# A change to a kernel

A Trainium2 kernel in raw Bass. Each change is traced through the code before it is run; then its result is given, and at the end why.

## The inputs

From the reference program:

~~~python
kernel_name = 'mk_xattn_seq_d2_seqx_r4_8f3493'
~~~

The reference program's inputs, by name, type and shape:

~~~text
x: float32 [2, 1024, 256]
ctx_768: float32 [2, 77, 192]
mask_BxS_bf0: bool [2, 1024]
mask_BxS2_bf0: bool [2, 77]
L0_xattn_ln1_g: float32 [256]
L0_xattn_ln1_b: float32 [256]
L0_xattn_ln2_g: float32 [256]
L0_xattn_ln2_b: float32 [256]
L0_xattn_ln3_g: float32 [256]
L0_xattn_ln3_b: float32 [256]
L0_xattn_sa_wq: float32 [256, 1024]
L0_xattn_sa_wk: float32 [256, 1024]
L0_xattn_sa_wv: float32 [256, 1024]
L0_xattn_sa_wo: float32 [1024, 256]
L0_xattn_sa_bo: float32 [256]
L0_xattn_ca_wq: float32 [256, 1024]
L0_xattn_ca_wk: float32 [192, 1024]
L0_xattn_ca_wv: float32 [192, 1024]
L0_xattn_ca_wo: float32 [1024, 256]
L0_xattn_ca_bo: float32 [256]
L0_xattn_ff_w1: float32 [256, 2048]
L0_xattn_ff_b1: float32 [2048]
L0_xattn_ff_w2: float32 [1024, 256]
L0_xattn_ff_b2: float32 [256]
L1_xattn_ln1_w: float32 [256]
L1_xattn_ln1_b: float32 [256]
L1_xattn_qkv_w: float32 [256, 768]
L1_xattn_qkv_b: float32 [768]
L1_xattn_proj_w: float32 [256, 256]
L1_xattn_proj_b: float32 [256]
L1_xattn_ln2_w: float32 [256]
L1_xattn_ln2_b: float32 [256]
L1_xattn_q_w: float32 [256, 256]
L1_xattn_q_b: float32 [256]
L1_xattn_k_w: float32 [192, 256]
L1_xattn_k_b: float32 [256]
L1_xattn_v_w: float32 [192, 256]
L1_xattn_v_b: float32 [256]
L1_xattn_out_w: float32 [256, 256]
L1_xattn_out_b: float32 [256]
L1_xattn_ln3_w: float32 [256]
L1_xattn_ln3_b: float32 [256]
L1_xattn_mlp1_w: float32 [256, 1024]
L1_xattn_mlp1_b: float32 [1024]
L1_xattn_mlp2_w: float32 [1024, 256]
L1_xattn_mlp2_b: float32 [256]
~~~

## The kernel

This version passes the check below. Parts that the changes do not touch are left out, as marked.

~~~python
from contextlib import ExitStack
import concourse.bass as bass
from concourse import mybir
F32 = mybir.dt.float32
F32R = mybir.dt.float32r
BF16 = mybir.dt.bfloat16
U8 = mybir.dt.uint8
ALU = mybir.AluOpType
ACT = mybir.ActivationFunctionType
AX = mybir.AxisListType
P = 128
B, T, D = 2, 1024, 256
TC, DC = 77, 192
NT = B * T
TT = NT // P
KD = D // P
KC, CW = 2, DC // 2
HEADS = 16
# ... lines 19 to 22 left out
HALF = 512
DMA = 16
QT = T // P
def fetch_early(sp, prefetch):
    for dst, src, sem in prefetch:
        sp.dma_start(dst, src).then_inc(sem, DMA)
# ... lines 29 to 39 left out
    def __init__(self, sem, n=0):
        self.sem, self.n = sem, n
# ... lines 42 to 46 left out
def thin_attention(nc, name, ctx, hT, ident, key_low, causal_rows, w):
    G, dh, SLOT = 4, 16, 64
    NG = HEADS // G
    NI = NG * B
    KT = T // P
    PAIRS = G // 2
    VW = dh + 2
    VALL = HEADS * VW + 16
    NPB = 3
    NBANK = 3
    SCALE = float(dh) ** -0.5
# ... lines 58 to 71 left out
    top = [
        [(0, 0, 128), (4, 512, 128)], [(1, 0, 256), (5, 512, 256)], [(2, 0, 384)], [(6, 512, 384)], [(3, 0, 512)],
        [(7, 512, 512)], [(4, 0, 512)], [(5, 0, 512)], [(6, 0, 512)], [(7, 0, 512)],
    ]
# ... lines 76 to 108 left out
        slot, drained, free, last = {}, {}, {}, {}
# ... lines 110 to 126 left out
    def unit(i, s):
        return i * NB + s
    def diagonals(i, s):
        return i * ND + sum(on_diagonal[:s + 1])
    def right(n, shape, dt=F32):
        return ctx.enter_context(nc.sbuf_tensor(f"{name}_{n}", shape, dt, side="right"))
    def sem(n):
        return ctx.enter_context(nc.semaphore(f"{name}_{n}"))
# ... lines 135 to 137 left out
    wqk, wv = right("wqk", [P, KD, NG, 2, G * dh]), right("wv", [P, KD, D])
# ... lines 139 to 144 left out
    rows = recip[:, 0:2 * P].rearrange("p (s n) -> p s n", s=2)
# ... lines 146 to 150 left out
    cleared = sem("cleared")
    zeroed, emptied, blanked = sem("zeroed"), sem("emptied"), sem("blanked")
# ... lines 153 to 161 left out
    exp_done = sem("exp_done")
# ... lines 163 to 169 left out
    scaled = sem("scaled")
# ... lines 171 to 205 left out
    def bank(i, item, k=0):
# ... lines 207 to 264 left out
        at = slice(item[1] * PW, (item[1] + 1) * PW)
# ... lines 266 to 278 left out
        at = slice(item[1] * PW, (item[1] + 1) * PW)
# ... lines 280 to 347 left out
    def invert(dve, i):
        dve.wait_ge(den_in, DMA * (i + 1))
        dve.reciprocal(den[:, i % 2, :], den[:, i % 2, :]).then_inc(inverted, 1)
# ... lines 351 to 376 left out
    def scale(pool, oT, i):
        g, b = divmod(i, B)
        pool.wait_ge(recip_in, DMA * G * (i + 1))
        dst = oT[:, g, b * T:(b + 1) * T]
        nc.gpsimd.tensor_tensor(dst, dst, recip[:], ALU.mult).then_inc(scaled, 1)
    def run(oT, w_out, prefetch):
        with ExitStack() as own:
            def sb(n, shape, dt=F32):
                return own.enter_context(nc.sbuf_tensor(f"{name}_{n}", shape, dt))
            def ps(n, shape):
                return own.enter_context(nc.psum_tensor(f"{name}_{n}", shape, F32))
# ... lines 388 to 506 left out
                    def exponent(i, s, r):
                        n = unit(i, s)
                        act.wait_ge(score_full, n * PAIRS + r + 1)
                        if n >= NPB:
                            act.wait_ge(pv_done, n - NPB + 1)
                        cols = sum(seg[2] for seg in bins[s])
                        nc.scalar.activation(p_buf[:, n % NPB, 2 * r:2 * r + 2, 0:cols], score_ps[r][:, :, 0:cols], ACT.Exp,
                                             scale=SCALE).then_inc(exp_done, 1)
                    def take(i, h):
                        g, b = divmod(i, B)
                        act.wait_ge(pv_done, unit(i, (LOWER, NB)[h]))
                        at = slice(b * T + h * HALF, b * T + (h + 1) * HALF)
                        nc.scalar.activation(oT[:, g, at], out_ps[:], ACT.Identity).then_inc(out_taken, 1)
# ... lines 520 to 532 left out
                def _(dve):
                    for i, item in late:
                        drain(dve, i, item)
                    for i in range(NI):
                        for s in range(NB):
                            for ahead, item in lanes[s]:
                                if i + ahead < NI:
                                    drain(dve, i + ahead, item)
                            if s == 5 and i >= 1:
                                invert(dve, i - 1)
# ... lines 543 to 613 left out
        def right(n, shape, dt=F32):
            return ctx.enter_context(nc.sbuf_tensor(f"{name}_{n}", shape, dt, side="right"))
        def sem(n):
            return ctx.enter_context(nc.semaphore(f"{name}_{n}"))
        self.nc, self.a, self.w, self.width = nc, a, w, width
        self.x, self.x_src, self.ln, self.lns = x, x_src, ln, lns
        self.hT, self.oT, self.wv = hT, oT, wv
        self.ident, self.ones, self.ctxT, self.key_low, self.ctx_low = ident, ones, ctxT, key_low, ctx_low
        self.wqk = right("wqk", [P, 2, KD, width])
        self.w_hi, self.w_lo = [right(n, [P, 2, KD, width], F32R) for n in ("w_hi", "w_lo")]
        self.h_hi, self.h_lo = [right(n, [P, KD, NT], F32R) for n in ("h_hi", "h_lo")]
# ... lines 625 to 635 left out
        self.v_full, self.v_made = sem("v_full"), sem("v_made")
# ... lines 637 to 640 left out
        self.step = Step(norm_sems["stat"].sem)
        self.ln_in, self.x_in = norm_sems["loaded"].sem, [s.sem for s in x_in]
        self.var_done, self.sd_done, self.normed, self.turn_full, self.h_done, self.h_high, self.h_low = (
            norm_sems[n].sem for n in ("var_done", "sd_done", "normed", "turn_full", "h_done", "h_high", "h_low"))
# ... lines 645 to 659 left out
        def rows(c):
            sp.dma_start(self.x[:, 4 * c:4 * c + 4, :], self.x_src[:, 4 * c:4 * c + 4, :]).then_inc(self.x_in[c], DMA)
        at = slice(0, self.width)
# ... lines 663 to 682 left out
        self.nc.gpsimd.affine_select(out=self.ident[:], in_=self.ident[:], compare_op=ALU.not_equal, fill=1.0, base=0,
                                     pattern=[[-1, P]], channel_multiplier=1).then_inc(self.made, 1)
# ... lines 685 to 690 left out
        u, step = g % 2, self.step
# ... lines 692 to 706 left out
        u, step = g % 2, self.step
# ... lines 708 to 768 left out
        at = slice(tile * P, (tile + 1) * P)
# ... lines 770 to 773 left out
        parts = [(hs[:, k, at], ws[:, k, :]) for k in range(KD)
                 for hs, ws in ((self.h_hi, self.v_hi), (self.h_hi, self.v_lo), (self.h_lo, self.v_hi))]
        for m, (hs, ws) in enumerate(parts):
# ... lines 777 to 814 left out
def wide_attention(nc, name, hT, ident, ones, first_w, oT, spare, prefetch=()):
    G, dh = 2, 64
    NG = HEADS // G
    KT = T // P
    HALVES = 2
    STEPS = HALVES * KT
    UNITS = STEPS // 2
    NPB = 4
# ... lines 823 to 825 left out
    SCALE = float(dh) ** -0.5
# ... lines 827 to 851 left out
    NV = 2 * TT
# ... lines 853 to 855 left out
    for table, base, counts in ((lanes_first, lanes_first, (2, 2, 2, 2, 1, 1, 0, 0)), (lanes_second, lanes, [1] * UNITS),
                                (lanes_third, lanes, [1] * UNITS)):
        for u, count in enumerate(counts):
# ... lines 859 to 915 left out
    def bank(item, k=0):
# ... lines 917 to 937 left out
        first = [item[0] for _, item in table].index("m") + 1
# ... lines 939 to 954 left out
        def sb(n, shape, dt=F32):
            return ctx.enter_context(nc.sbuf_tensor(f"{name}_{n}", shape, dt))
        def ps(n, shape):
            return ctx.enter_context(nc.psum_tensor(f"{name}_{n}", shape, F32))
        def sem(n):
            return ctx.enter_context(nc.semaphore(f"{name}_{n}"))
        q_hi, q_lo, k_hi, k_lo = [sb(n, [P, B, T], F32R) for n in ("q_hi", "q_lo", "k_hi", "k_lo")]
        h_hi, h_lo = first_w.h_hi, first_w.h_lo
# ... lines 963 to 981 left out
        v_full, v_made = first_w.v_full, first_w.v_made
# ... lines 983 to 990 left out
        exp_done = sem("exp_done")
# ... lines 992 to 996 left out
        scaled = sem("scaled")
# ... lines 998 to 1085 left out
                def turn(g, b, item):
                    pe.wait_ge(joined, lin(g, b, HALVES, item[1] + 1))
                    pe.transpose(front_ps[bank(item)][0:G * QH, 0:P], m_row[:].rearrange("p g t -> p (g t)"),
                                 ident[:]).then_inc(front_full, 1)
# ... lines 1090 to 1208 left out
                def exponent(g, b, s):
                    if not (is_first(g, b) and s < NPB):
                        act.wait_ge(pv_done, lin(g, b, STEPS, s - NPB + 1))
                        act.wait_ge(added, lin(g, b, NADD, sums(s - NPB) if s >= NPB else sums(s + STEPS - NPB) - NADD))
                    act.wait_ge(score_full, lin(g, b, TILES, (s + 1) * G))
                    nc.scalar.activation(p_buf[:, s % NPB], score_ps[s % len(score_ps)][:], ACT.Exp,
                                         scale=SCALE).then_inc(exp_done, G)
# ... lines 1216 to 1223 left out
                def take(g, b, h):
                    act.wait_ge(pv_done, lin(g, b, STEPS, KT * (h + 1)))
                    nc.scalar.activation(out_cols(g, b, h), out_ps[:], ACT.Identity).then_inc(out_taken, 1)
# ... lines 1227 to 1344 left out
                def invert(g, b, h, piece):
                    if piece == 0:
                        dve.wait_ge(den_taken, lin(g, b, HALVES, h + 1))
                    at = slice(piece * PIECE, (piece + 1) * PIECE)
                    dve.reciprocal(recip[:, h, at], recip[:, h, at]).then_inc(inverted, 1)
# ... lines 1350 to 1454 left out
def cross_attention(nc, name, cfg, hT, ctxT, ident, kv, w, oT, prefetch=()):
    dh, biased = cfg["dh"], cfg["biased"]
    wide = dh == 64
    HR = P // dh
    QG = HEADS // HR
    PAIRS, CH = HEADS // 2, NT // HALF
    VW = 64 if wide else 32
    UNITS = PAIRS * CH
    PQ = 1 if wide else HR // 2
    TQ = HALF // P
    U = 2 * TQ
    SCALE = float(dh) ** -0.5
    DA = HEADS * dh
    VC = min(DA, HALF)
    NV = B * DA // VC
    NS = 4
    KVB = 3
    O_LAG, T_LAG, D_LAG, C_LAG = (2, 1, 1, 3) if wide else (3, 2, 2, 4)
    def pair(n):
        return n % PAIRS
    def chunk(n):
        return n // PAIRS
    def batch(n):
        return chunk(n) * HALF // T
    def group(n):
        return pair(n) * 2 // HR
    def v_needed(n):
        return pair(n) * 2 * dh // VC * B + batch(n) + 1
    PACK = 1 if wide else 2
# ... lines 1484 to 1487 left out
        first = pair(n) // PACK * 2 * PACK % HR + pair(n) % PACK
# ... lines 1489 to 1491 left out
    with ExitStack() as ctx:
        def sb(n, shape, dt=F32):
            return ctx.enter_context(nc.sbuf_tensor(f"{name}_{n}", shape, dt))
        def ps(n, shape):
            return ctx.enter_context(nc.psum_tensor(f"{name}_{n}", shape, F32))
        def sem(n):
            return ctx.enter_context(nc.semaphore(f"{name}_{n}"))
        wk, wv, wq, bk, bv, bq = (kv.get(n) for n in ("wk", "wv", "wq", "bk", "bv", "bq"))
        w_in, w_count = kv["sem"], kv["count"]
        keys = sb("keys", [P, QG, HR, B, TC])
        v_all = sb("v_all", [P, PAIRS, B, 2, VW])
        k_sb = sb("k_sb", [P, 2, B, TC])
        own = sb("own", [P, HR])
        q_sb = sb("q_sb", [P, 2, HALF])
        s_sb = sb("s_sb", [P, NS, U, TC])
        top = sb("top", [P, 2, U])
        total = sb("total", [P, 2, U])
        inv = sb("inv", [P, 2, U])
        probs = sb("probs", [P, 2, U, P])
        turned = sb("turned", [P, 2, 2, HALF])
        if wide:
            wq_hi, wq_lo = [sb(n, [P, KD, DA], F32R) for n in ("wq_hi", "wq_lo")]
            h_hi, h_lo = [sb(n, [P, 2, KD, HALF], F32R) for n in ("h_hi", "h_lo")]
            wq_high, wq_split, h_high, h_split = sem("wq_high"), sem("wq_split"), sem("h_high"), sem("h_split")
        q_ps = ps("q_ps", [P, HALF])
        s_ps = [ps(f"s_ps{i}", [P, 2, HALF]) for i in range(2)]
        t_ps = ps("t_ps", [P, 2, HALF])
        o_ps = ps("o_ps", [P, HALF])
        kv_bank = [t_ps[:, 0, :], t_ps[:, 1, :], o_ps[:]]
        made, cleared, zeroed = sem("made"), sem("cleared"), sem("zeroed")
        k_full, k_out, k_set = sem("k_full"), sem("k_out"), sem("k_set")
        v_full, v_set = sem("v_full"), sem("v_set")
        q_full, q_done = sem("q_full"), sem("q_done")
        s_full, s_taken = sem("s_full"), sem("s_taken")
        topped, shifted = sem("topped"), sem("shifted")
        exp_done = sem("exp_done")
        total_done, inv_done = sem("total_done"), sem("inv_done")
        scaled = sem("scaled")
        t_full, t_done = sem("t_full"), sem("t_done")
        o_full, o_done = sem("o_full"), sem("o_done")
        def scores(n):
            return s_ps[n % 2][:, :, 0:TQ * TC].rearrange("p h (u k) -> p h u k", u=TQ)
# ... lines 1534 to 1540 left out
        def rows(c):
            return slice(c * HALF, (c + 1) * HALF)
        def coming_rows(n):
            c, at = divmod(n - 1, PAIRS)
            return c + 1 if wide and at == 0 and 2 <= c + 1 < CH else None
        def slots(step):
            for n in range(UNITS + C_LAG):
                step(n)
        def unit(n):
            return 0 <= n < UNITS
        with nc.Block() as block:
            @block.sync
            def _(sp):
                with nc.allow_non_contiguous_dma("small vectors"):
                    fetch_early(sp, prefetch)
# ... lines 1556 to 1563 left out
                def keys_of(g):
                    bank_free(g)
                    for k in range(KC):
                        mm = pe.matmul(kv_bank[g % KVB][:, 0:B * TC].rearrange("p (b t) -> p b t", b=B),
                                       wk[0:CW, k, g * P:(g + 1) * P], ctxT[0:CW, :, k, 0:TC],
                                       start=(k == 0), stop=(k == KC - 1))
                    mm.then_inc(k_full, 1)
                def values_of(i):
                    b, c = i % B, i // B
                    bank_free(QG + i)
                    for k in range(KC):
                        mm = pe.matmul(kv_bank[(QG + i) % KVB][0:TC, 0:VC], ctxT[0:CW, b, k, 0:TC],
                                       wv[0:CW, k, c * VC:(c + 1) * VC], start=(k == 0), stop=(k == KC - 1))
                    mm.then_inc(v_full, 1)
# ... lines 1578 to 1644 left out
                def slot(n):
                    if n:
                        score(n)
                    query(n + 1)
                    weighted(n - O_LAG)
                    turn(n - T_LAG)
# ... lines 1651 to 1653 left out
                def keys_of(g):
                    act.wait_ge(k_full, g + 1)
                    if g >= 2:
                        act.wait_ge(k_set, B * (g - 1))
                    nc.scalar.activation(k_sb[:, g % 2], kv_bank[g % KVB][:, 0:B * TC].rearrange("p (b t) -> p b t", b=B),
                                         ACT.Identity, bias=bk[:, g:g + 1] if biased else 0.0).then_inc(k_out, 1)
# ... lines 1660 to 1668 left out
                def exponent(n):
                    if not unit(n):
                        return
                    act.wait_ge(shifted if biased else s_taken, n + 1)
                    e = s_sb[:, n % NS]
                    nc.scalar.activation(e, e, ACT.Exp, scale=SCALE).then_inc(exp_done, 1)
                def evict(n):
                    if not unit(n):
                        return
                    act.wait_ge(t_full, n + 1)
                    if n >= 2:
                        act.wait_ge(o_full, n - 1)
                    nc.scalar.activation(turned[:, n % 2], t_ps[:], ACT.Identity).then_inc(t_done, 1)
                def weights_high(p):
                    nc.scalar.activation(wq_hi[:, :, part(p)], wq[:, :, part(p)], ACT.Identity).then_inc(wq_high, 1)
                def rows_high(c):
                    if c >= 2:
                        act.wait_ge(q_full, PAIRS * (c - 1))
                    nc.scalar.activation(h_hi[:, c % 2], hT[:, :, rows(c)], ACT.Identity).then_inc(h_high, 1)
# ... lines 1688 to 1712 left out
            def _(dve):
                def keys_of(g):
                    dve.wait_ge(k_out, g + 1)
                    for b in range(B):
                        dve.tensor_tensor(keys[:, g, :, b, :], k_sb[:, g % 2, b, :].unsqueeze(1).to_broadcast((P, HR, TC)),
                                          own[:].unsqueeze(2).to_broadcast((P, HR, TC)), ALU.mult).then_inc(k_set, 1)
                def values_of(i):
# ... lines 1720 to 1726 left out
                    src = kv_bank[(QG + i) % KVB][0:TC, 0:VC].rearrange("p (m j e d) -> p m j e d", j=2, e=PACK, d=dh)
# ... lines 1728 to 1732 left out
                def take(n):
# ... lines 1734 to 1755 left out
                def invert(n):
# ... lines 1757 to 1767 left out
                def copy(n):
# ... lines 1769 to 1772 left out
                    if wide:
                        dve.tensor_copy(oT[:, pair(n), at], o_ps[:]).then_inc(o_done, 1)
                    else:
                        of_four = pair(n) // PACK
                        r = slice(64 * (of_four % 2), 64 * (of_four % 2) + 64)
                        dve.tensor_copy(oT[r, of_four // 2, at], o_ps[r, :]).then_inc(o_done, 1)
                def weights_low(p):
                    dve.wait_ge(wq_high, p + 1)
                    dve.tensor_tensor(wq_lo[:, :, part(p)], wq[:, :, part(p)], wq_hi[:, :, part(p)].bitcast(F32),
                                      ALU.subtract).then_inc(wq_split, 1)
                def rows_low(c):
                    dve.wait_ge(h_high, c + 1)
                    dve.tensor_tensor(h_lo[:, c % 2], hT[:, :, rows(c)], h_hi[:, c % 2].bitcast(F32),
                                      ALU.subtract).then_inc(h_split, 1)
                dve.wait_ge(w_in, DMA * w_count)
# ... lines 1788 to 1796 left out
                dve.wait_ge(cleared, 1)
# ... lines 1798 to 1803 left out
                def slot(n):
# ... lines 1805 to 1818 left out
            def _(pool):
                pool.memset(own[:], 1.0).then_inc(made, 1)
                pool.wait_ge(made, 1)
                nc.gpsimd.affine_select(out=own[:], in_=own[:], compare_op=ALU.is_ge, fill=0.0, base=0,
                                        pattern=[[-dh, HR]], channel_multiplier=1).then_inc(made, 1)
                pool.wait_ge(made, 2)
                nc.gpsimd.affine_select(out=own[:], in_=own[:], compare_op=ALU.is_ge, fill=0.0, base=dh - 1,
                                        pattern=[[dh, HR]], channel_multiplier=-1).then_inc(made, 1)
                pool.memset(v_all[:], 0.0).then_inc(cleared, 1)
                pool.memset(probs[:], 0.0).then_inc(zeroed, 1)
                pool.wait_ge(zeroed, 1)
                def shift(n):
                    if not biased or not unit(n):
                        return
                    e = s_sb[:, n % NS]
                    pool.wait_ge(topped, n + 1)
                    nc.gpsimd.tensor_tensor(e, e, top[:, n % 2, :].unsqueeze(2).to_broadcast((P, U, TC)),
                                            ALU.subtract).then_inc(shifted, 1)
                def scale(n):
                    if not unit(n):
                        return
                    pool.wait_ge(inv_done, n + 1)
                    if n >= 2:
                        pool.wait_ge(t_full, n - 1)
                    nc.gpsimd.tensor_tensor(probs[:, n % 2, :, 0:TC], s_sb[:, n % NS],
                                            inv[:, n % 2, :].unsqueeze(2).to_broadcast((P, U, TC)),
                                            ALU.mult).then_inc(scaled, 1)
                def slot(n):
# ... lines 1847 to 1852 stand in the diff
    return [(x[:, c * XCHUNK:(c + 1) * XCHUNK, :], src[:, c * XCHUNK:(c + 1) * XCHUNK, :], s.sem)
            for c, s in enumerate(sems)]
class Shared:
    def __init__(self, sem):
        self.sem, self.base = sem, 0
    def since(self, value):
        return self.base + value
    def advance(self, by):
        self.base += by
NORM_SEMS = ("loaded", "x_ready", "prod_full", "summed", "stat", "var_done", "sd_done", "normed", "turn_full",
             "h_done", "h_high", "h_low", "w_high", "w_low", "src_high", "src_low_even", "src_low_odd", "stored")
def project_norm(nc, shared, name, src, wts, loads, early, x, ln, hT, ident, out, prefetch=(), x_in=None, x_src=None,
                 beside=Beside(), split=None, parts=False, lag=1):
    groups, at = [], 0
    for size in [GROUP] * (TT // GROUP - 1) + [1] * GROUP:
        groups.append((at, size))
        at += size
    assert at == TT
    NG = len(groups)
    RING = 2 * GROUP
    group_of = [i for i, (first, size) in enumerate(groups) for _ in range(size)]
    NPROD = 3 if beside.n_banks else 4
    with ExitStack() as ctx:
        def sb(n, shape, dt=F32):
            return ctx.enter_context(nc.sbuf_tensor(f"{name}_{n}", shape, dt))
# ... lines 1878 to 1889 left out
        turned = [ctx.enter_context(nc.psum_tensor(f"{name}_turned{i}", [P, KD, GROUP * P], F32)) for i in range(2)]
# ... lines 1891 to 1903 left out
        h_high, h_low = shared["h_high"], shared["h_low"]
# ... lines 1905 to 1908 left out
        def chunk(i):
            first, size = groups[i]
            return (first + size - 1) // XCHUNK
        def tiles_of(i):
            return range(groups[i][0], sum(groups[i])) if GROUP <= groups[i][0] else ()
        def low_part(engine, j):
            at = slice(j * P, (j + 1) * P)
            engine.tensor_tensor(s_lo[:, j % RING], src[:, :, at], s_hi[:, j % RING].bitcast(F32),
                                 ALU.subtract).then_inc(src_low[j % 2].sem, 1)
# ... lines 1918 to 2010 left out
                def turn(i):
                    first, size = groups[i]
                    pe.wait_ge(normed.sem, normed.since(i + 1))
                    if i >= 2:
                        pe.wait_ge(h_done.sem, h_done.since(i - 1))
                    for k in range(KD):
                        for t in range(size):
                            mm = pe.transpose(turned[i % 2][:, k, t * P:(t + 1) * P],
                                              hn[:, i % 2, t, k * P:(k + 1) * P], ident[:])
                    mm.then_inc(turn_full.sem, 1)
# ... lines 2021 to 2173 left out
        self.h_hi, self.h_lo = h_hi, h_lo
        self.sync, self.scalar, self.vector = sync, scalar, vector
def hidden_layer(nc, name, ctx, w1, b1, gated):
# ... lines 2177 to 2180 left out
    def right(n, shape, dt=F32):
        return ctx.enter_context(nc.sbuf_tensor(f"{name}_{n}", shape, dt, side="right"))
    def sem(n):
        return ctx.enter_context(nc.semaphore(f"{name}_{n}"))
    h_hi, h_lo = [right(n, [P, KD, NT], F32R) for n in ("h_hi", "h_lo")]
# ... lines 2186 to 2223 left out
    def run(hid, prefetch):
        with ExitStack() as own:
# ... lines 2226 to 2229 left out
            with nc.Block() as block:
                @block.sync
                def _(sp):
                    with nc.allow_non_contiguous_dma("small vectors"):
                        fetch_early(sp, prefetch)
                    with sp.Fori(1, MT // 2, 1) as i:
                        for u in range(2):
                            sp.wait_ge(last, i * (2 * NC4) + (u - 1) * NC4)
                            load(sp, i * 2 + u, u)
                @block.tensor
                def _(pe):
                    def tile(i, u, _split):
                        mt = i * 2 + u
                        pe.wait_ge(w_split, mt + 1)
                        for c in range(NC4):
                            for n in range(NB):
# ... lines 2246 to 2250 left out
                                parts = [(ws[:, u, n, k, :], hs[:, k, at]) for k in range(KD)
# ... lines 2252 to 2273 left out
                def _(dve):
                    def tile(i, u, ahead):
# ... lines 2276 to 2280 left out
                        for c in range(NC4):
# ... lines 2282 to 2287 left out
                            dve.scalar_tensor_tensor(out=dst, in0=bank(u, c, 1)[:], scalar=bb[:, u, 1:2],
                                                     in1=gate[:, c, :], op0=ALU.add, op1=ALU.mult).then_inc(done, 1)
                    walk(dve, tile)
    return Split(h_hi, h_lo, sync_ahead, scalar_ahead, vector_ahead), run
def decoder_blocks(nc, a, out):
# ... lines 2293 to 2302 left out
    with ExitStack() as ctx, ExitStack() as thin_ctx:
        def keep(n, shape, dt=F32):
            return ctx.enter_context(nc.sbuf_tensor(n, shape, dt))
        def scoped(n, shape, dt=F32):
            return nc.sbuf_tensor(n, shape, dt)
        norm_sems = {n: Shared(ctx.enter_context(nc.semaphore(f"norm_{n}"))) for n in NORM_SEMS}
        norm_in = norm_sems["loaded"].sem
        kv_in = [ctx.enter_context(nc.semaphore(f"kv_in{i}")) for i in range(2)]
        ident, ones = keep("ident", [P, P]), keep("ones", [P, 64])
        ctxT = keep("ctxT", [P, B, KC, TC + 1])
# ... lines 2313 to 2315 left out
        hT = keep("hT", [P, KD, NT])
# ... lines 2317 to 2321 left out
            out.append((wts["bias"][:], row(bias).to_broadcast((P, D)), norm_in))
            return out + (ln_loads(*ln) if ln else [])
        x_in = [Shared(ctx.enter_context(nc.semaphore(f"x_in{c}"))) for c in range(TT // XCHUNK)]
        wide = {"G": 2, "dh": 64, "biased": False}
        NG = HEADS // 2
        with scoped("o0", [P, NG, NT]) as oT:
            with scoped("w_out0", [P, NG, D]) as w_out, scoped("bias_out0", [P, D]) as bias_out:
                first_ctx = ctx.enter_context(ExitStack())
                wv = w_out[:].rearrange("p g n -> p (g n)").rearrange("p (k n) -> p k n", k=KD)
                first_w = Opening(nc, "sa0", first_ctx, a, {n: by_rows(L0[f"sa_w{n}"]) for n in "qkv"}, 2 * 64, x, x_dram,
                                  (L0["ln1_g"], L0["ln1_b"]), lns, hT, oT, wv, ident, ones, ctxT, key_low, ctx_low,
                                  norm_sems, x_in)
                wts = {"w": w_out, "bias": bias_out, "ln": lns}
                loads = norm_loads(wts, [(w_out[:], by_rows(L0["sa_wo"]))], L0["sa_bo"], (L0["ln2_g"], L0["ln2_b"]))
                wide_attention(nc, "sa0", hT, ident, ones,
                               first_w, oT, x, loads)
                first_w.advance()
                first_ctx.close()
                with scoped("wk0", [P, KC, HEADS * 64]) as wk, scoped("wv0", [P, KC, HEADS * 64]) as wv, \
                        scoped("wq0", [P, KD, HEADS * 64]) as wq:
                    fetch_kv = [(wk[0:CW], by_rows(L0["ca_wk"], CW), kv_in[0]), (wv[0:CW], by_rows(L0["ca_wv"], CW), kv_in[0]),
                                (wq[:], by_rows(L0["ca_wq"]), kv_in[0])]
                    kv = {"wk": wk, "wv": wv, "wq": wq, "sem": kv_in[0], "count": len(fetch_kv)}
# ... lines 2345 to 2351 stand in the diff
                                 parts=True)
                    loads = norm_loads(wts, [(w_out[:], by_rows(L0["ff_w2"]))], L0["ff_b2"], (L1["ln1_w"], L1["ln1_b"]))
                    hidden(oT, loads)
                early, run, finish = thin_attention(nc, "sa1", thin_ctx, hT, ident, key_low, a["causal_rows"],
                                                    {"qkv": by_rows(L1["qkv_w"]), "bias": column(L1["qkv_b"]),
                                                     "bias_row": row(L1["qkv_b"])})
                project_norm(nc, norm_sems, "pf0", oT, wts, loads, True, x, True, hT, ident, None, beside=early)
        thin = {"G": 4, "dh": 16, "biased": True}
        NG = HEADS // 4
        with scoped("w_out1", [P, NG, D]) as w_out, scoped("bias_out1", [P, D]) as bias_out, \
                scoped("o1", [P, NG, NT]) as oT:
            wts = {"w": w_out, "bias": bias_out, "ln": lns}
            def padded(ap):
                v = ap.rearrange("(g j d) n -> j d g n", g=NG, j=4)
                return [(w_out[32 * j:32 * j + 16, :, :], v[j]) for j in range(4)]
            loads = norm_loads(wts, padded(L1["proj_w"]), L1["proj_b"], (L1["ln2_w"], L1["ln2_b"]))
            run(oT, w_out, loads)
            with scoped("wk1", [P, KC, D]) as wk, scoped("wv1", [P, KC, D]) as wv, \
                    scoped("bk1", [P, D // P]) as bk, scoped("bv1", [P, D]) as bv, \
                    scoped("wq1", [P, KD, D]) as wq, scoped("bq1", [P, D // P]) as bq:
                fetch_kv = [(wk[0:CW], by_rows(L1["k_w"], CW), kv_in[1]), (wv[0:CW], by_rows(L1["v_w"], CW), kv_in[1]),
                            (bk[:], L1["k_b"].rearrange("(g p) -> p g", p=P), kv_in[1]),
                            (bv[:], row(L1["v_b"]).to_broadcast((P, D)), kv_in[1]),
                            (wq[:], by_rows(L1["q_w"]), kv_in[1]),
                            (bq[:], L1["q_b"].rearrange("(g p) -> p g", p=P), kv_in[1])]
                kv = {"wk": wk, "wv": wv, "wq": wq, "bk": bk, "bv": bv, "bq": bq, "sem": kv_in[1], "count": len(fetch_kv)}
                project_norm(nc, norm_sems, "po1", oT, wts, loads, True, x, True, hT, ident, None, fetch_kv,
                             beside=finish(oT), lag=2)
                thin_ctx.close()
                loads = norm_loads(wts, [(w_out[:, 0:D // P, :], by_rows(L1["out_w"]))], L1["out_b"],
# ... lines 2382 to 2387 left out
            project_norm(nc, norm_sems, "pc1", oT[:, 0:D // P, :], wts, loads, True, x, True, hT, ident, None, split=split, lag=2)
        with scoped("w_out2", [P, 4 * D // P, D]) as w_out, scoped("bias_out2", [P, D]) as bias_out, \
                scoped("hid1", [P, 4 * D // P, NT]) as hid:
            wts = {"w": w_out, "bias": bias_out, "ln": lns}
            loads = norm_loads(wts, [(w_out[:], by_rows(L1["mlp2_w"]))], L1["mlp2_b"], None)
            hidden(hid, loads)
            ff_ctx.close()
            project_norm(nc, norm_sems, "pf1", hid, wts, loads, True, x, False, hT, ident, out_dram, parts=True)
def causal_rows():
    import numpy as np
    rows = np.zeros((64, 2, P), np.float32)
    rows[32, 0, :] = 1.0
    for r in range(-(-P // CAUSAL_STEP)):
        first = CAUSAL_STEP * r
# ... lines 2402 to 2406 left out
def kernel(**inputs):
# ... lines 2408 to 2416 left out
    rows = causal_rows()
    arrays["in_causal_rows"] = rows
    aps["causal_rows"] = nc.dram_tensor("in_causal_rows", rows.shape, F32, kind="ExternalInput").ap()
# ... lines 2420 to 2423 left out
~~~

## The check

Each version is built for the chip and then run in the instruction-level simulator with its race detector on. The run must end, and the outputs must be finite and agree with the reference within bounds. A version can fail by a data race, a semaphore race, a deadlock, NaN or inf, wrong values, a read of memory that it has not written, or a refusal by the build. The simulator fills memory that was never written with NaN and refuses most reads of bytes that still belong to an earlier tile. The race detector takes semaphore waits and drains, with what follows from them, as order. Queue order serves between TensorE's matmuls and transposes, except in the row-tile case below; on another engine it does not order a compute instruction's write after an earlier compute instruction's read, whatever the distance. It also counts as data races, when nothing orders them, two engines on one PSUM bank and 32-partition quadrant, reads included; two matmuls from different row tiles of one tiling mode into one bank and quadrant; and two Pool instructions in which different Q7 cores both read or both write the same 16 partitions, the cores being counted from each operand's start partition. A wait on an engine's compute instruction covers its earlier compute instructions. Most reads of SBUF or PSUM bytes last written under another tensor's name are refused, padding included.

## Change 1, to the kernel above

~~~diff
--- before.py
+++ after.py
@@ -1847,6 +1847,348 @@
                     scale(n - D_LAG)
                     shift(n)
                 slots(slot)
+def folded_attention(nc, name, hT, ctxT, ident, kv, oT, prefetch=()):
+    dh = 64
+    PAIRS = HEADS // 2
+    GH = HEADS // 2
+    GP = PAIRS // 2
+    CH, TQ = NT // HALF, HALF // P
+    UNITS = CH * 2 * TQ
+    PAIR = 2
+    KEYS, HK = GH * TC, GH * TC // 2
+    PK = 2 * TC
+    DA = HEADS * dh
+    VC = HALF
+    NV = B * DA // VC
+    NS = 4
+    T_LAG, O_LAG, C_LAG = 3, 4, 5
+    SCALE = float(dh) ** -0.5
+    def chunk(n):
+        return n // (2 * TQ)
+    def group(n):
+        return n // TQ % 2
+    def tile(n):
+        return n % TQ
+    def batch(n):
+        return chunk(n) * HALF // T
+    def unit(n):
+        return 0 <= n < UNITS
+    def coming_rows(n):
+        c, at = divmod(n, 2 * TQ)
+        return c + 1 if at == 2 and 2 <= c + 1 < CH else None
+    with ExitStack() as ctx:
+        def sb(n, shape, dt=F32):
+            return ctx.enter_context(nc.sbuf_tensor(f"{name}_{n}", shape, dt))
+        def ps(n, shape):
+            return ctx.enter_context(nc.psum_tensor(f"{name}_{n}", shape, F32))
+        def sem(n):
+            return ctx.enter_context(nc.semaphore(f"{name}_{n}"))
+        wk, wv, wq = kv["wk"], kv["wv"], kv["wq"]
+        w_in, w_count = kv["sem"], kv["count"]
+        m_hi, m_lo = [sb(n, [P, KD, B, HEADS * TC], F32R) for n in ("m_hi", "m_lo")]
+        h_hi, h_lo = [sb(n, [P, 2, KD, HALF], F32R) for n in ("h_hi", "h_lo")]
+        own = sb("own", [P, 2])
+        v_all = wq[:].rearrange("p k (r b j d) -> p (k r) b j d", b=B, j=2, d=dh)
+        s_sb = sb("s_sb", [P, NS, GH, TC])
+        top = sb("top", [P, 2, GH])
+        total = sb("total", [P, 2, GH])
+        inv = sb("inv", [P, 2, GH])
+        probs = wk[:].rearrange("p u (h t) -> p u h t", t=P)
+        turned = sb("turned", [P, 2, GH, PAIR, P])
+        s_ps = [ps(f"s_ps{i}", [P, 2, HALF]) for i in range(2)]
+        t_ps = ps("t_ps", [P, 2, HALF])
+        o_ps = ps("o_ps", [P, 2, HALF])
+        t_cols = t_ps[:].rearrange("p b n -> p (b n)")
+        o_cols = o_ps[:].rearrange("p b n -> p (b n)")
+        wq_turned = oT[:, :, (CH - 1) * HALF:(CH - 1) * HALF + D]
+        keys = oT[:, :, (CH - 2) * HALF:(CH - 2) * HALF + B * PK]
+        m_bank = [s_ps[0], s_ps[1], s_ps[0], s_ps[1], t_ps, o_ps, t_ps, o_ps]
+        v_bank = [t_ps[:, 0, :], t_ps[:, 1, :], o_ps[:, 0, :], o_ps[:, 1, :]]
+        own_made, cleared, zeroed = sem("own_made"), sem("cleared"), sem("zeroed")
+        wq_full, wq_set = sem("wq_full"), sem("wq_set")
+        k_full, k_set = sem("k_full"), sem("k_set")
+        m_full, m_high, m_split = sem("m_full"), sem("m_high"), sem("m_split")
+        h_high, h_split = sem("h_high"), sem("h_split")
+        v_full, v_set = sem("v_full"), sem("v_set")
+        s_full, s_taken = sem("s_full"), sem("s_taken")
+        topped, exp_done = sem("topped"), sem("exp_done")
+        total_done, inv_done = sem("total_done"), sem("inv_done")
+        scaled = sem("scaled")
+        t_full, t_done = sem("t_full"), sem("t_done")
+        o_full, o_done = sem("o_full"), sem("o_done")
+        def scores(n):
+            return s_ps[n % 2][:, :, 0:HK].rearrange("p h (u k) -> p h u k", k=TC)
+        def halves(ap):
+            return ap.rearrange("p (h u) k -> p h u k", h=2)
+        def rows(c):
+            return slice(c * HALF, (c + 1) * HALF)
+        def k_cols(p):
+            i = p % GP
+            return o_ps[:, i // 2, i % 2 * PK:i % 2 * PK + PK].rearrange("p (b t) -> p b t", b=B)
+        def m_cols(p):
+            return m_bank[p][:, :, 0:B * PK].rearrange("p k (b n) -> p k b n", b=B)
+        def m_part(ms, p):
+            return ms[:, :, :, p * PK:(p + 1) * PK]
+        def slots(step):
+            for n in range(UNITS + C_LAG + 1):
+                step(n)
+        with nc.Block() as block:
+            @block.sync
+            def _(sp):
+                with nc.allow_non_contiguous_dma("small vectors"):
+                    fetch_early(sp, prefetch)
+            @block.tensor
+            def _(pe):
+                def turn_weights(g):
+                    if g:
+                        pe.wait_ge(wq_set, g)
+                    for i in range(GP):
+                        for k in range(KD):
+                            at = (i * KD + k) * P
+                            mm = pe.transpose(t_cols[:, at:at + P], wq[:, k, (g * GP + i) * P:(g * GP + i + 1) * P], ident[:])
+                    mm.then_inc(wq_full, 1)
+                def keys_of(g):
+                    if g:
+                        pe.wait_ge(k_set, g * GP)
+                    for p in range(g * GP, (g + 1) * GP):
+                        for k in range(KC):
+                            mm = pe.matmul(k_cols(p), wk[0:CW, k, p * P:(p + 1) * P], ctxT[0:CW, :, k, 0:TC],
+                                           start=(k == 0), stop=(k == KC - 1))
+                        mm.then_inc(k_full, 1)
+                def fold(p):
+                    pe.wait_ge(wq_set, p // GP + 1)
+                    pe.wait_ge(k_set, 2 * GP if m_bank[p] is o_ps else p + 1)
+                    if p % GP >= 2:
+                        pe.wait_ge(m_split, p - 1)
+                    for k in range(KD):
+                        mm = pe.matmul(m_bank[p][:, k, 0:B * PK], wq_turned[:, p, k * P:(k + 1) * P], keys[:, p, :],
+                                       start=True, stop=True)
+                    mm.then_inc(m_full, 1)
+                def values_of(i):
+                    b, c = i % B, i // B
+                    pe.wait_ge(m_split, PAIRS - 1 if i < 2 else PAIRS)
+                    for k in range(KC):
+                        mm = pe.matmul(v_bank[i][0:TC, 0:VC], ctxT[0:CW, b, k, 0:TC],
+                                       wv[0:CW, k, c * VC:(c + 1) * VC], start=(k == 0), stop=(k == KC - 1))
+                    mm.then_inc(v_full, 1)
+                def score(n):
+                    if not unit(n):
+                        return
+                    c, g, b = chunk(n), group(n), batch(n)
+                    if tile(n) == 0:
+                        pe.wait_ge(h_split, c + 1)
+                        pe.wait_ge(m_split, (g + 1) * GP)
+                    if n >= 2:
+                        pe.wait_ge(s_taken, n - 1)
+                    at = slice(tile(n) * P, (tile(n) + 1) * P)
+                    parts = [(hs, ms, k) for k in range(KD) for hs, ms in ((h_hi, m_hi), (h_hi, m_lo), (h_lo, m_hi))]
+                    for i, (hs, ms, k) in enumerate(parts):
+                        for h in range(2):
+                            k0 = g * KEYS + h * HK
+                            mm = pe.matmul(s_ps[n % 2][:, h, 0:HK], hs[:, c % 2, k, at], ms[:, k, b, k0:k0 + HK],
+                                           start=(i == 0), stop=(i == len(parts) - 1))
+                    mm.then_inc(s_full, 1)
+                def turn(n):
+                    if not unit(n):
+                        return
+                    pe.wait_ge(scaled, n + 1)
+                    if n:
+                        pe.wait_ge(t_done, n)
+                    else:
+                        pe.wait_ge(v_set, 2)
+                    for h in range(GH):
+                        mm = pe.transpose(t_cols[:, h * P:(h + 1) * P], probs[:, n % 2, h, :], ident[:])
+                    mm.then_inc(t_full, 1)
+                def weighted(n):
+                    if not unit(n) or n % PAIR != PAIR - 1:
+                        return
+                    q = n // PAIR
+                    pe.wait_ge(t_done, n + 1)
+                    if q:
+                        pe.wait_ge(o_done, q)
+                    else:
+                        pe.wait_ge(v_set, NV)
+                    for p in range(GP):
+                        for j in range(2):
+                            mm = pe.matmul(o_cols[dh * j:dh * j + dh, p * PAIR * P:(p + 1) * PAIR * P],
+                                           v_all[:, group(n) * GP + p, batch(n), j, :],
+                                           turned[:, q % 2, 2 * p + j].rearrange("p u t -> p (u t)"),
+                                           start=True, stop=True, skip_group_check=True)
+                    mm.then_inc(o_full, 1)
+                pe.wait_ge(w_in, DMA * w_count)
+                turn_weights(0)
+                keys_of(0)
+                for p in range(GP):
+                    fold(p)
+                turn_weights(1)
+                keys_of(1)
+                score(0)
+                fold(GP)
+                score(1)
+                for p in range(GP + 1, PAIRS):
+                    fold(p)
+                for i in range(NV):
+                    values_of(i)
+                def slot(n):
+                    if n >= 2:
+                        score(n)
+                    turn(n - T_LAG)
+                    weighted(n - O_LAG)
+                slots(slot)
+            @block.scalar
+            def _(act):
+                def weights_turned(g):
+                    act.wait_ge(wq_full, g + 1)
+                    nc.scalar.activation(wq_turned[:, g * GP:(g + 1) * GP, :], t_cols.rearrange("p (i n) -> p i n", i=GP),
+                                         ACT.Identity).then_inc(wq_set, 1)
+                def folded_high(p):
+                    act.wait_ge(m_full, p + 1)
+                    nc.scalar.activation(m_part(m_hi, p), m_cols(p), ACT.Identity).then_inc(m_high, 1)
+                def rows_high(c):
+                    if c >= 2:
+                        act.wait_ge(s_full, 2 * TQ * (c - 1))
+                    nc.scalar.activation(h_hi[:, c % 2], hT[:, :, rows(c)], ACT.Identity).then_inc(h_high, 1)
+                def exponent(n):
+                    if not unit(n):
+                        return
+                    act.wait_ge(s_taken, n + 1)
+                    e = s_sb[:, n % NS]
+                    nc.scalar.activation(e, e, ACT.Exp, scale=SCALE).then_inc(exp_done, 1)
+                def evict(n):
+                    if not unit(n):
+                        return
+                    q = n // PAIR
+                    act.wait_ge(t_full, n + 1)
+                    if q >= 2:
+                        act.wait_ge(o_full, q - 1)
+                    nc.scalar.activation(turned[:, q % 2, :, n % PAIR, :], t_cols.rearrange("p (h t) -> p h t", t=P),
+                                         ACT.Identity).then_inc(t_done, 1)
+                def store(n):
+                    if not unit(n) or n % PAIR != PAIR - 1:
+                        return
+                    act.wait_ge(o_full, n // PAIR + 1)
+                    first = chunk(n) * HALF + (tile(n) - (PAIR - 1)) * P
+                    nc.scalar.activation(oT[:, group(n) * GP:(group(n) + 1) * GP, first:first + PAIR * P],
+                                         o_cols.rearrange("p (i n) -> p i n", i=GP), ACT.Identity).then_inc(o_done, 1)
+                act.wait_ge(w_in, DMA * w_count)
+                weights_turned(0)
+                rows_high(0)
+                for p in range(GP):
+                    folded_high(p)
+                weights_turned(1)
+                folded_high(GP)
+                exponent(0)
+                folded_high(GP + 1)
+                exponent(1)
+                for p in range(GP + 2, PAIRS):
+                    folded_high(p)
+                rows_high(1)
+                def slot(n):
+                    if n >= 3:
+                        exponent(n - 1)
+                    evict(n - T_LAG)
+                    store(n - C_LAG)
+                    if coming_rows(n) is not None:
+                        rows_high(coming_rows(n))
+                slots(slot)
+            @block.vector
+            def _(dve):
+                def keys_of(p):
+                    dve.wait_ge(k_full, p + 1)
+                    dve.tensor_tensor(keys[:, p, :].rearrange("p (b j t) -> p b j t", b=B, j=2),
+                                      k_cols(p).unsqueeze(2).to_broadcast((P, B, 2, TC)),
+                                      own[:].unsqueeze(1).unsqueeze(3).to_broadcast((P, B, 2, TC)), ALU.mult).then_inc(k_set, 1)
+                def folded_low(p):
+                    dve.wait_ge(m_high, p + 1)
+                    dve.tensor_tensor(m_part(m_lo, p), m_cols(p), m_part(m_hi, p).bitcast(F32),
+                                      ALU.subtract).then_inc(m_split, 1)
+                def rows_low(c):
+                    dve.wait_ge(h_high, c + 1)
+                    dve.tensor_tensor(h_lo[:, c % 2], hT[:, :, rows(c)], h_hi[:, c % 2].bitcast(F32),
+                                      ALU.subtract).then_inc(h_split, 1)
+                def values_of(i):
+                    b, c = i % B, i // B
+                    n_pairs = VC // dh // 2
+                    dve.wait_ge(v_full, i + 1)
+                    src = v_bank[i][0:TC, 0:VC].rearrange("p (r j d) -> p r j d", r=n_pairs, j=2)
+                    dve.tensor_copy(v_all[0:TC, c * n_pairs:(c + 1) * n_pairs, b, :, 0:dh], src).then_inc(v_set, 1)
+                def take(n):
+                    if not unit(n):
+                        return
+                    dve.wait_ge(s_full, n + 1)
+                    if n >= 2:
+                        dve.wait_ge(s_taken, n - 1)
+                    dve.tensor_reduce(top[:, n % 2, :].rearrange("p (h u) -> p h u", h=2), scores(n), AX.X,
+                                      ALU.max).then_inc(topped, 1)
+                    dve.wait_ge(topped, n + 1)
+                    if n >= NS:
+                        dve.wait_ge(scaled, n - NS + 1)
+                    dve.tensor_tensor(halves(s_sb[:, n % NS]), scores(n),
+                                      top[:, n % 2, :].rearrange("p (h u) -> p h u", h=2).unsqueeze(3).to_broadcast(
+                                          (P, 2, GH // 2, TC)), ALU.subtract).then_inc(s_taken, 1)
+                def invert(n):
+                    if not unit(n):
+                        return
+                    u = n % 2
+                    dve.wait_ge(exp_done, n + 1)
+                    if n >= 2:
+                        dve.wait_ge(inv_done, n - 1)
+                    dve.tensor_reduce(total[:, u, :], s_sb[:, n % NS], AX.X, ALU.add).then_inc(total_done, 1)
+                    dve.wait_ge(total_done, n + 1)
+                    if n >= 2:
+                        dve.wait_ge(scaled, n - 1)
+                    dve.reciprocal(inv[:, u, :], total[:, u, :]).then_inc(inv_done, 1)
+                dve.wait_ge(w_in, DMA * w_count)
+                dve.wait_ge(own_made, 3)
+                for p in range(GP):
+                    keys_of(p)
+                rows_low(0)
+                for p in range(GP):
+                    folded_low(p)
+                for p in range(GP, PAIRS):
+                    keys_of(p)
+                take(0)
+                folded_low(GP)
+                take(1)
+                folded_low(GP + 1)
+                invert(0)
+                folded_low(GP + 2)
+                folded_low(GP + 3)
+                dve.wait_ge(cleared, 1)
+                for i in range(NV):
+                    values_of(i)
+                rows_low(1)
+                def slot(n):
+                    if n >= 2:
+                        take(n)
+                        invert(n - 1)
+                    if coming_rows(n) is not None:
+                        rows_low(coming_rows(n))
+                slots(slot)
+            @block.gpsimd
+            def _(pool):
+                pool.memset(own[:], 1.0).then_inc(own_made, 1)
+                pool.wait_ge(own_made, 1)
+                nc.gpsimd.affine_select(out=own[:], in_=own[:], compare_op=ALU.is_ge, fill=0.0, base=0,
+                                        pattern=[[-dh, 2]], channel_multiplier=1).then_inc(own_made, 1)
+                pool.wait_ge(own_made, 2)
+                nc.gpsimd.affine_select(out=own[:], in_=own[:], compare_op=ALU.is_ge, fill=0.0, base=dh - 1,
+                                        pattern=[[dh, 2]], channel_multiplier=-1).then_inc(own_made, 1)
+                pool.wait_ge(wq_full, 2)
+                pool.memset(wq[:], 0.0).then_inc(cleared, 1)
+                pool.wait_ge(k_full, PAIRS)
+                pool.memset(wk[:], 0.0).then_inc(zeroed, 1)
+                pool.wait_ge(zeroed, 1)
+                def scale(n):
+                    if not unit(n):
+                        return
+                    pool.wait_ge(inv_done, n + 1)
+                    if n >= 2:
+                        pool.wait_ge(t_full, n - 1)
+                    nc.gpsimd.tensor_tensor(probs[:, n % 2, :, 0:TC], s_sb[:, n % NS],
+                                            inv[:, n % 2, :].unsqueeze(2).to_broadcast((P, GH, TC)),
+                                            ALU.mult).then_inc(scaled, 1)
+                slots(scale)
 GROUP = 2
 XCHUNK = 4
 def x_loads(x, src, sems):
@@ -2345,7 +2687,7 @@
                     project_norm(nc, norm_sems, "po0", oT, wts, loads, True, x, True, hT, ident, None, fetch_kv, x_in, x_dram,
                                  parts=True)
                     loads = norm_loads(wts, [(w_out[:], by_rows(L0["ca_wo"]))], L0["ca_bo"], (L0["ln3_g"], L0["ln3_b"]))
-                    cross_attention(nc, "ca0", wide, hT, ctxT, ident, kv, {}, oT, loads)
+                    folded_attention(nc, "ca0", hT, ctxT, ident, kv, oT, loads)
                 with ExitStack() as ff_ctx:
                     split, hidden = hidden_layer(nc, "ff0", ff_ctx, by_rows(L0["ff_w1"]), column(L0["ff_b1"]), True)
                     project_norm(nc, norm_sems, "pc0", oT, wts, loads, True, x, True, hT, ident, None, split=split,
~~~

### Trace

1. The diff, hunk by hunk.
 - Hunk 1 adds `folded_attention`. SBUF: `m_hi`, `m_lo`, `h_hi`, `h_lo`, `own`, `s_sb`, `top`, `total`, `inv`, `turned`. Views: `v_all` over `wq`, `probs` over `wk`, `wq_turned` and `keys` over `oT`. PSUM: `s_ps` twice, `t_ps`, `o_ps`, two banks each.
 - Its PE prologue transposes weights (`wq_full`, `wq_set`), makes keys in `o_ps` (`k_full`, `k_set`), folds (`m_full`, `m_high`, `m_split`) and makes values (`v_full`, `v_set`).
 - Its steady loop covers `score`, `take`, `exponent`, `invert`, `scale`, `turn`, `evict`, `weighted` and `store`.
 - Hunk 2 swaps the `cross_attention` call for `folded_attention(nc, "ca0", hT, ctxT, ident, kv, oT, loads)`.

2. Space. New bytes per partition: `m_hi` and `m_lo` 2·2·2·1232·4 = 39424; `h_hi` and `h_lo` 16384; `s_sb` 4·8·77·4 = 9856; `turned` 2·8·2·128·4 = 16384; small tiles about 200. The total is near 82250. The replaced wide function held `keys` 9856, `v_all` 8192, `k_sb` 1232, `q_sb` 4096, `s_sb` 9856, `probs` 8192, `turned` 8192, and 32768 for the high and low splits, about 82400. There is no growth. PSUM is 2+2+2+2 = 8 banks, exactly all of them. Space closes.

3. Views. `wq` is [128, 2, 1024]; splitting 1024 as (r b j d) gives r = 4, and (k r) merges to 8, so `v_all` is [128, 8, 2, 2, 64]. `wk` as (h t) is [128, 2, 8, 128] for `probs`. `wq_turned` is columns 1536 to 1791 of `oT` and `keys` columns 1024 to 1331, which are disjoint. Each view keeps its parent's name, so no foreign-name read arises from them.

4. Do the overlays get cleared too early? `pool.wait_ge(wq_full, 2)` precedes the `wq` memset, and both weight transposes are then done. `pool.wait_ge(k_full, PAIRS)` is 8, so every read of `wk` is finished before its memset. DVE waits `cleared` 1 before writing `v_all[0:TC]`, and `scale` follows `zeroed` 1. The overlays are ordered.

5. The key prologue on PE: `for p in range(g * GP, (g + 1) * GP):` runs two matmuls into `k_cols(p)`, then `mm.then_inc(k_full, 1)` inside the p loop. `k_cols` is `o_ps[:, i // 2, i % 2 * PK:i % 2 * PK + PK]`, with PK = 154. Thus:
 - p = 0: i = 0, bank 0 of `o_ps`, columns 0 to 153, `k_full` becomes 1.
 - p = 1: i = 1, the same bank 0, columns 154 to 307, `k_full` becomes 2.
 - p = 2 and p = 3: bank 1, `k_full` 3 and 4.

6. Question: does DVE read bank 0 while PE may still write it? DVE runs `dve.wait_ge(k_full, p + 1)` and then `tensor_tensor` with `k_cols(p)` as input. For p = 0 it needs only `k_full` 1. The matmuls for p = 1 sit right behind on PE with no wait between: the only wait in `keys_of` is `if g: pe.wait_ge(k_set, g * GP)`, outside the loop, skipped for g = 0. DVE's earlier waits, `w_in` and `own_made` 3, come from DMA and Pool and say nothing of the p = 1 matmuls. So a DVE read of bank 0 on all four quadrants and PE writes to bank 0 on all four quadrants have no order.

7. Could disjoint columns excuse it? No: the Trainium skill's PSUM page states that two engines on one bank and 32-partition quadrant collide even at different addresses, and that guards belong on bank × quadrant. The check counts the same. The overlap is also likely in time: DVE is blocked on `k_full` 1 and is released just as PE begins p = 1. The pattern repeats at p = 2 with 3 in bank 1, at 4 with 5, and at 6 with 7; for the second group `k_set` 4 frees the banks but orders nothing within a pair.

8. Fold banks. `fold(p)` writes both banks of a two-bank tensor and increments `m_full` once after both. p = 2 reuses `s_ps[0]` after `m_split` 1; p = 6 reuses `t_ps` after `m_split` 5. p = 5 enters `o_ps` after `k_set` 8, and p = 4 enters `t_ps` after `wq_set` 2. ACT reads first, and DVE follows on `m_high`, so the two readers never meet. These close.

9. Values and scores. `values_of(0)` and `values_of(1)` take the two `t_ps` banks after `m_split` 7; i = 2 and 3 take the two `o_ps` banks after 8. Each bank has one owner at a time. `score(0)` waits `m_split` 4, and unit 2 waits `s_taken` 1; the last, unit 31, waits `s_taken` 30. `take` reads twice before incrementing, and the topped wait orders the pair.

10. Steady loop. `turn(0)` waits `v_set` 2, later ones `t_done` n. `weighted(1)` waits `v_set` 4; at n = 3, q = 1, it waits `o_done` 1. `evict` for q = 2 waits `o_full` 1. `weighted` writes column tiles j = 0 and 1 at partitions 0 and 64, with 256 columns per pair and full-depth K, so no row tiles differ. `store` for chunk 2 overwrites `keys` long after `m_split` 8.

11. Deadlock in the prologue? PE `fold(2)` needs `m_split` 1 and DVE has done `keys_of(0..3)` by then; DVE's later `keys_of(4)` follows `folded_low(3)`, whose fold PE issues before `keys_of(1)`. ACT's `exponent(0)` needs `s_taken` 1, which DVE gives in `take(0)` right after `keys_of(7)`. `invert(0)` needs `exp_done` 1, placed before `folded_high(5)` on ACT. No cycle appears.

12. Operand legality. The key multiply has one PSUM input and one SBUF input, and Pool touches only SBUF. `m_part` and `m_cols` agree at [128, 2, 2, 154]. Fold matmuls are 308 wide and score matmuls 308, under 512. Nothing here invites a refusal.

13. Weighing. The unordered DVE read against the next pair's matmul in one `o_ps` bank exists on every schedule, at the first key pair, before any output. It is ranked first and nothing else competes. The forecast is a data race through a PSUM bank conflict.

Verdict before the run: it fails with a data race (chance of passing: 5 in 100).

### Result

The version failed with a data race.

~~~text
PsumBankConflict: PSUM bank conflict (core 0): DVE READ(ca0_o_ps) and the earlier PE WRITE(ca0_o_ps) both use PSUM bank 6, partitions 0-31, and nothing orders them: the earlier instruction is PE instruction #3668 and engine DVE is only synchronized with PE instructions through #3666.
Prior Instruction I-6529 :  PE Matmult out=[dt.float32@ca0_o_ps_set+154:[[1024, 128], [1, 154]]] in=[dt.float32@ctxT_set+78:[[312, 96], [156, 2], [1, 77]], dt.float32@wk0_set+1152:[[2048, 96], [1, 128]]] start_tensor_calc=False stop_tensor_calc=True tile_size=(128, 128) tile_position=(0, 0)  update:S[ca0_k_full]++1
Current Instruction I-7732 : DVE TensorTensor wait:S[ca0_k_full]>=1 out=[dt.float32@o0_set+1024:[[16384, 128], [1, 308]]] in=[dt.float32@ca0_o_ps_set:[[1024, 128], [77, 2], [0, 2], [1, 77]], dt.float32@ca0_own_set:[[2, 128], [0, 2], [1, 2], [0, 77]]] op=AluOpType.mult  update:S[ca0_k_set]++1
~~~

## Trying a fix

Step 6 found it. PE #3668 is the `stop` matmul of p = 1 at column 154. DVE's p = 0 multiply waits `ca0_k_full` >= 1, covering PE through #3666. DVE must wait for both pairs of its bank; `k_set` already guards the group's reuse.

~~~diff
--- before.py
+++ after.py
@@ -2095,5 +2095,5 @@
             def _(dve):
                 def keys_of(p):
-                    dve.wait_ge(k_full, p + 1)
+                    dve.wait_ge(k_full, p // 2 * 2 + 2)
                     dve.tensor_tensor(keys[:, p, :].rearrange("p (b j t) -> p b j t", b=B, j=2),
                                       k_cols(p).unsqueeze(2).to_broadcast((P, B, 2, TC)),
~~~

The waits become 2, 2, 4, 4, 6, 6, 8, 8, so every read of a bank follows both of its pairs. PE issues four pairs with no wait inside a group, and `k_set` 4 needs only `k_full` 4, so no deadlock arises. Counts and space stay the same. The other bank handovers recount cleanly; the remaining risk is a later fault or a numerical one that the early stop hid. Chance of passing: 86 in 100.

The patched version passed the check.

The run confirms the patch in the simulator, with no second fault behind the first; the patched version was not run on a chip. It cures the fault: DVE now reads a bank of `o_ps` only after both of its pairs are written. It gives up only the unsafe overlap of DVE's first multiply in a bank with PE's second pair there. Steps 8 to 10 show the other handovers guarded, so no other place needs mending.

## Why change 1 failed

The rule that decides the case is in the Trainium skill's PSUM page and in the check: two engines may not access one bank and 32-partition quadrant at once, even at disjoint columns.

Before the change, `cross_attention` gave each key group a bank of its own, `kv_bank[g % KVB]`, and raised `k_full` once, after that group's last matmul. One signal then covered all the writes that the group made to its bank.

A chip would be exposed too: the page measured TensorE writes against VectorE reads as raising `PSUM_COLLISION`, with wrong data read. This kernel on a chip: not run.

The trace in hindsight. The forecast was right. Steps 5 to 7 decided it, and the message bears them out.

Step 11 leaves out that `take(0)` also waits `s_full` 1, from `score(0)`, which PE issues before `fold(GP)`. The conclusion of no cycle stands; the patched version confirms it.

That version also settles the doubts on space, overlays and operands in the simulator.

To carry over. When a change packs several matmul outputs into one PSUM bank and signals each separately, check that each write to a bank and quadrant that another engine reads is ordered either before that read or after it. A wait for the reader's own columns alone does not order the writes to the other columns that the writing engine issues after them.
